# A change to a kernel

A Trainium2 kernel in raw Bass. Each change is traced through the code before it is run; then its result is given, and at the end why.

## The inputs

From the reference program:

~~~python
kernel_name = 'mk_seq_preln_d1_jaxref_r4_b75da5'
~~~

The reference program's inputs, by name, type and shape:

~~~text
L0_attn_x: float32 [4, 2048, 256]
L0_attn_Wq: float32 [256, 256]
L0_attn_bq: float32 [256]
L0_attn_Wk: float32 [256, 256]
L0_attn_bk: float32 [256]
L0_attn_Wv: float32 [256, 256]
L0_attn_bv: float32 [256]
L0_attn_Wo: float32 [256, 256]
L0_attn_bo: float32 [256]
L0_attn_prior_lambda: float32 []
L0_ffn_wqkv: float32 [2, 256, 1536]
L0_ffn_q_scale: float32 [2, 64]
L0_ffn_k_scale: float32 [2, 64]
L0_ffn_wo: float32 [2, 512, 256]
L0_ffn_ln_g: float32 [2, 256]
L0_ffn_ln_b: float32 [2, 256]
L0_ffn_w1: float32 [2, 256, 1364]
L0_ffn_b1: float32 [2, 1364]
L0_ffn_w2: float32 [2, 682, 256]
L0_ffn_b2: float32 [2, 256]
~~~

## The kernel

This version passes the check below. Parts that the changes do not touch are left out, as marked.

~~~python
from contextlib import ExitStack
import numpy as np
import concourse.bass as bass
from concourse import mybir
F32 = mybir.dt.float32
BF16 = mybir.dt.bfloat16
F32R = mybir.dt.float32r
ALU = mybir.AluOpType
ACT = mybir.ActivationFunctionType
X = mybir.AxisListType.X
NB, L, D = 4, 2048, 256
W = L // 128
NT = NB * W
EPS = 1e-5
HA, DA = 16, 16
# ... lines 16 to 23 stand in the diff
    def wait_ge(self, sem, value):
        if self.seen.get(sem, 0) < value:
            self.eng.wait_ge(sem, value)
            self.seen[sem] = value
class Count:
    def __init__(self, sem):
        self.sem, self.n = sem, 0
    def on(self, inst, by=1):
        inst.then_inc(self.sem, by)
        self.n += by
        return self.n
class Phase:
    def __init__(self, nc, tag):
        self.nc, self.tag, self.ctx, self.held = nc, tag, ExitStack(), []
    def sem(self, name):
        self.held.append(self.nc.alloc_semaphore(f"{self.tag}_{name}"))
        return self.held[-1]
    def close(self):
        self.nc.clear_and_free_semaphores(self.held)
        self.nc.all_engine_barrier()
        self.ctx.close()
    def sems(self, name, n):
        return [self.sem(f"{name}{i}") for i in range(n)]
    def sb(self, name, shape, dt=F32):
        return self.ctx.enter_context(self.nc.sbuf_tensor(f"{self.tag}_{name}", shape, dt))
# ... lines 49 to 65 left out
def windows(r0):
    a, e = max(r0 - BAND, 0), min(r0 - BAND + WIN, L)
    while a < e:
        z = min(e, (a // 512 + 1) * 512)
        yield a // 512, a % 512, a - (r0 - BAND), z - a
        a = z
# ... lines 72 to 86 stand in the diff
        while n in units:
            n += 1
        units[n] = what
        return n
    for b in range(NB):
        n0 = b * S
        if b:
            n = n0 + 2
# ... lines 95 to 116 stand in the diff
class Slots:
    def __init__(self):
        self.bank, self.n, self.held, self.turn = {}, [0] * 7, set(), 0
    def take(self, key, n_banks, hold=False):
        self.turn += 1
        while self.turn % n_banks in self.held:
            self.turn += 1
        i = self.turn % n_banks
        self.n[i] += 1
        self.bank[key] = (i, self.n[i])
        if hold:
            self.held.add(i)
    def drop(self, key):
        self.held.discard(self.bank[key][0])
HOLDS = ("project", "values", "out_project")
# ... lines 132 to 138 stand in the diff
        nonlocal n_hT
# ... lines 140 to 146 stand in the diff
            hT_end[n_hT] = what
        t.take(what, n_banks, what[0] in HOLDS)
    def rest(what):
        t.drop(what)
        if what[0] == "project":
            tick("proj", what)
        if what[0] == "out_project":
# ... lines 154 to 172 stand in the diff
        todo, later = later, []
        g1, qb = divmod(n + LEAD, W)
        p1 = n + LEAD < NS
        for c in range(2):
            if p1:
                t.take(("p1", g1, qb, c), 3)
        if after:
            rest(after)
# ... lines 181 to 196 stand in the diff
            t.take(what, 3)
    for what in later:
        t.take(what, 3)
    for w0 in range(0, W, 2):
        unit(("out_T", NB - 1, w0), 7)
        unit(("out_project", NB - 1, w0), 7)
        rest(("out_project", NB - 1, w0))
    return t.bank, before_main, ver, hT_end, count
def attention(nc, xs, x1, a):
# ... lines 206 to 214 stand in the diff
    xc = [sb(f"xc{i}", [128, 4, D]) for i in range(2)]
    hT = [sb(f"hT{i}", [128, 2, 512]) for i in range(2)]
    wt = {n: sb("w" + n, [128, 2, D]) for n in "qkvo"}
# ... lines 218 to 224 stand in the diff
    gw = sb("gw", [128, 512 + WIDE0 + 128])
    tmp = [sb(f"tmp{i}", [128, 512]) for i in range(2)]
    g1, g2 = tmp[0][0:96, 0:WIN], tmp[1][0:96, 0:WIN]
    osb = sb("osb", [128, 512])
    junk = sb("junk", [128, 512], BF16)
    sel = sb("sel", [96, 32], BF16)
    self32 = sb("self32", [96, 32])
    lam, lam4 = sb("lam", [128, 1]), sb("lam4", [128, 1])
    nh = sb("nh", [128, 4])
    st = sb("st", [128, 4, 6])
    mv, mv2 = sb("mv", [128, W, 2]), sb("mv2", [128, 4, 2])
# ... lines 236 to 244 stand in the diff
    po = ph.ps("po", [128, 512])
    banks = [x[:, :] for x in bank] + [wide[i][:, c:c + 512] for i in range(2) for c in (0, 512)]
    units = unit_steps()
    slot, before_main, ver, hT_end, count = attention_tables(units)
# ... lines 249 to 260 stand in the diff
    def x_in(key):
        k = where[key]
        return s_x[k % 2], 16 * (k // 2 + 1)
# ... lines 264 to 271 stand in the diff
            i, k = slot[key]
            if k > 1:
                pe.wait_ge(s_free[i], k - 1)
            if i > 2 and k == before_main[i] + 1:
# ... lines 276 to 289 stand in the diff
            pe.wait_ge(s_free[i], k)
            return hT[ver[what] % 2]
# ... lines 292 to 305 stand in the diff
                    m = eng.matmul(bk[:, i * D:i * D + D], src[:, cc, o:o + 128], wt["v"][:, cc, :], start=cc == 0, stop=cc == 1)
            m.then_inc(full, 1)
        def out_T(what):
            _, b, w0 = what
            bk, full = claim(what)
            i, k = slot["out", b * HA + HA - 1]
            pe.wait_ge(s_free[i], k)
            for i in range(2):
                for c in range(2):
                    m = eng.transpose(bk[:, c * 256 + i * 128:c * 256 + i * 128 + 128], at[:, w0 + i, c * 128:c * 128 + 128], ident[:, :])
            m.then_inc(full, 1)
        def out_project(what):
            _, b, w0 = what
            bk, full = claim(what)
            src = hT_in(what, ("out_T", b, w0))
            for i in range(2):
                o = ((w0 + i) % 4) * 128
                for c in range(2):
                    m = eng.matmul(bk[:, i * D:i * D + D], src[:, c, o:o + 128], wt["o"][:, c, :], start=c == 0, stop=c == 1)
            m.then_inc(full, 1)
        work = dict(turned=turned, project=project, values=values, out_T=out_T, out_project=out_project)
# ... lines 327 to 353 stand in the diff
                return
            kb = n % W
            for u in halves_of(n):
                m = None
# ... lines 358 to 362 left out
                if m:
                    m.then_inc(s_wide[u], 1)
        def pv(n):
            if not 0 <= n < NS:
                return
            g, kb = divmod(n, W)
            b, h = divmod(g, HA)
            i, k = slot["values", b, 3, 1]
            pe.wait_ge(s_free[i], k)
# ... lines 372 to 374 left out
                pe.wait_ge(s_osb, g)
            for j in range(4):
                m = eng.matmul(po[32 * j:32 * j + DA + 1, :], v[b % 2][:, kb, h, :], pr[(2 * n + j // 2) % NP][:, (j % 2) * 512:(j % 2) * 512 + 512],
                               start=kb == 0, stop=kb == W - 1, skip_group_check=True)
# ... lines 379 to 387 stand in the diff
            for s in range(4):
# ... lines 389 to 413 stand in the diff
                finish_T(("out", n // W - 1))
        finish_T(("out", NB * HA - 1))
        for w0 in range(0, W, 2):
            out_T(("out_T", NB - 1, w0))
# ... lines 418 to 430 stand in the diff
            eng.activation(hT[ver[what] % 2][:, :, half * 256:half * 256 + 256], banks[i].rearrange("p (c n) -> p c n", c=2),
                           ACT.Copy).then_inc(s_free[i], 1)
        def out_T(what):
            o = (what[2] % 4) * 128
            i, k = slot[what]
# ... lines 436 to 457 stand in the diff
                if n > 1:
# ... lines 459 to 490 stand in the diff
                if g:
                    i, k = slot["out", g - 1]
                    act.wait_ge(s_full[i], k)
                eng.activation(osb[:, :], po[:, :], ACT.Copy).then_inc(s_osb, 1)
        for w0 in range(0, W, 2):
            out_T(("out_T", NB - 1, w0))
    def vector(eng):
        dve = Queue(eng)
        step = Count(s_dve)
        n_xs, junk_of = [0], []
        def stats(what):
            _, b, j = what
            src = xc_of((b, "v", j))
            dve.wait_ge(*x_in((b, "v", j)))
            for i in range(4):
                t = eng.bn_stats(st[:, i, :], src[:, i, :])
            dve.wait_ge(s_dve, step.on(t))
            for i in range(4):
                t = eng.bn_aggr(mv[:, 4 * j + i, :], st[:, i, :])
# ... lines 510 to 532 stand in the diff
            if b > 1:
                dve.wait_ge(s_pv, S * (b - 1))
            dve.wait_ge(s_full[i], k)
            for w in range(2):
                t = eng.tensor_tensor(v[b % 2][:, 4 * j + 2 * half + w, :, 0:DA], banks[i][:, w * D:w * D + D].rearrange("p (h d) -> p h d", d=DA),
                                      brow["v"][:, :].rearrange("p (h d) -> p h d", d=DA), ALU.add)
            t.then_inc(s_free[i], 1)
        def out_project(what):
            _, b, w0 = what
# ... lines 542 to 545 left out
            dve.wait_ge(*x_in(chunk(what)))
            dve.wait_ge(s_full[i], k)
            eng.tensor_tensor(x2, banks[i].rearrange("p (w d) -> p w d", d=D), x2, ALU.add).then_inc(s_free[i], 1)
            dve.wait_ge(s_free[i], k)
            eng.tensor_tensor(x2, x2, brow["o"][:, :].unsqueeze(1).to_broadcast([128, 2, D]), ALU.add).then_inc(s_x1r, 1)
# ... lines 551 to 554 left out
            dve.wait_ge(s_dve, step.on(t))
            for w in range(2):
                t = eng.bn_aggr(mv2[:, i0 + w, :], st[:, w, :])
            dve.wait_ge(s_dve, step.on(t))
            eng.tensor_scalar(ve[:, 0:2], mv2[:, i0:i0 + 2, 1], EPS, None, ALU.add).then_inc(s_ve, 1)
        def second(what):
            _, b, w0 = what
            i0 = w0 % 4
            dve.wait_ge(s_rstd, count["rstd"][what])
# ... lines 564 to 567 left out
        def pass1(n, c):
            g, qb = divmod(n + LEAD, W)
            if g >= NB * HA:
                return
            i, k = slot["p1", g, qb, c]
            dve.wait_ge(s_full[i], k)
            o = 512 * c - 128 * qb
            if -512 - BAND < o < 128 + BAND:
                if junk_of:
                    dve.wait_ge(*junk_of.pop())
                junk_of.append((s_free[i], k))
                t = eng.tensor_tensor_reduce(junk[:, :], banks[i], gw[:, o + WIDE0:o + WIDE0 + 512], 1.0, 0.0, ALU.add, ALU.max, mx[g % 2][:, qb, c:c + 1])
            else:
                t = eng.tensor_reduce(mx[g % 2][:, qb, c:c + 1], banks[i], X, ALU.max)
            t.then_inc(s_free[i], 1)
            if (qb, c) == (W - 1, 3):
                dve.wait_ge(s_free[i], k)
                dve.wait_ge(s_dve, step.on(eng.tensor_reduce(nm[:, :], mx[g % 2][:, :, :], X, ALU.max, negate=True)))
                if g:
# ... lines 587 to 602 stand in the diff
            i, k = slot[what]
            z = banks[i].rearrange("p (s j e) -> p s j e", s=4, j=4)
            dve.wait_ge(s_full[i], k)
            if g:
                i2, k2 = slot["out", g - 1]
                dve.wait_ge(s_free[i2], k2)
            t = step.on(eng.reciprocal(rc[:, :, :], z[:, :, :, DA]))
            if b and h == 0:
                i2, k2 = slot["out_T", b - 1, W - 2]
                dve.wait_ge(s_full[i2], k2)
# ... lines 613 to 625 stand in the diff
                stats(("stats", 0, j + 1))
# ... lines 627 to 639 stand in the diff
                dve.wait_ge(s_dve, step.on(eng.tensor_copy(gp[2][:, :], g2)))
                for i in range(3):
                    t = eng.tensor_copy(mt[32 * i:32 * i + 32, :], gp[i][32 * i:32 * i + 32, :])
# ... lines 643 to 652 stand in the diff
            pass1(n, 1)
            if norm:
                second(norm)
                norm = None
            if after:
                rest[after[0]](after)
                norm = after if after[0] == "out_project" else None
# ... lines 660 to 671 stand in the diff
            if n > 1 and n % W == 1:
                finish_T(("out", n // W - 1))
        finish_T(("out", NB * HA - 1))
        for w0 in range(0, W, 2):
            if norm:
                second(norm)
            norm = ("out_project", NB - 1, w0)
            out_project(norm)
        second(norm)
    def gpsimd(eng):
        pool = Queue(eng)
        n_ve = [0]
        def rstd(dst, n):
            n_ve[0] += 1
# ... lines 686 to 696 stand in the diff
        t.then_inc(s_nh, 1)
        pool.wait_ge(s_nh, 1)
        rstd(rs[:, 0:4], 4)
# ... lines 700 to 707 stand in the diff
                if after[0] == "project":
                    project_lo(after)
                if after[0] == "out_project":
                    i0 = after[2] % 4
                    rstd(rs2[:, i0:i0 + 2], 2)
                after = None
            if n in units:
# ... lines 715 to 717 left out
                after = units[n] if units[n][0] in ("project", "out_project") else None
        for w0 in range(0, W, 2):
            rstd(rs2[:, w0 % 4:w0 % 4 + 2], 2)
    def sync(eng):
        sp = Queue(eng)
        n_xs = [0]
        def load(k):
            if k < len(chunks):
# ... lines 726 to 754 stand in the diff
            if w0 % 4 == 2:
                k = where[b, "o", w0 // 4]
                sp.wait_ge(s_x1r, n_xs[0])
                eng.dma_start(x1[b, (w0 - 2) * 128:(w0 + 2) * 128, :].rearrange("(w p) d -> p w d", p=128), xc[k % 2][:, :, :]).then_inc(s_x1[k % 2], 16)
        def second(what):
            _, b, w0 = what
            if w0 % 4 == 2:
                k = where[b, "o", w0 // 4]
                n_st = sum(1 for c in chunks[:k + 1] if c[1] == "o" and where[c] % 2 == k % 2)
                if k + 2 < len(chunks):
                    sp.wait_ge(s_x1[k % 2], 16 * n_st)
                    sp.wait_ge(s_xs, b * 8 + w0 // 2 + 1)
# ... lines 767 to 769 left out
        for n in "vqko":
            eng.dma_start(wt[n][:, :, :], a["w" + n].rearrange("(c p) n -> p c n", p=128)).then_inc(s_const, 16)
        for n in "qk":
            eng.dma_start(bias[n][:, :], a["b" + n]).then_inc(s_const, 16)
        for n in "vo":
            eng.dma_start(brow[n][:, :], a["b" + n].partition_broadcast(128)).then_inc(s_const, 16)
        eng.dma_start(lam[:, :], a["lam"].partition_broadcast(128)).then_inc(s_const, 16)
        eng.dma_start(gt[:, :], a["prior"]).then_inc(s_const, 16)
        eng.dma_start(self32[:, :], a["sel"]).then_inc(s_const, 16)
# ... lines 779 to 785 stand in the diff
        for n in range(-LEAD, NS + 1):
            if n in packs:
                pack(packs[n])
            if norm:
# ... lines 790 to 801 stand in the diff
            if norm:
                second(norm)
            norm = ("out_project", NB - 1, w0)
            store(norm)
        second(norm)
        for s in range(2):
            sp.wait_ge(s_x1[s], 16 * sum(1 for c in chunks if c[1] == "o" and where[c] % 2 == s))
# ... lines 809 to 815 left out
HL, DL = 8, 64
NEG = -3.3895313892515355e38
FC, FW = 6, 114
ROUNDS = [(0, 112), (112, 15)]
PASSES = ((0, 0), (0, 1), (1, 0))
def rotary():
    half = np.arange(0, DL, 2, dtype=np.float32)
# ... lines 823 to 841 left out
def shift_in(eng, xs, dst, sem, g):
    t = 4 * g
    up = xs[:, t:t + 4, 128:256]
    for p, n in ROUNDS:
        eng.dma_start(dst[p + 1:p + 1 + n, :, :], up[p:p + n, :, :]).then_inc(sem, 16)
    o = int(t % W == 0)
    eng.dma_start(dst[0:1, o:4, :], xs[127:128, t - 1 + o:t + 3, 128:256]).then_inc(sem, 16)
def local_layer(nc, xs, layer, a):
    ph = Phase(nc, f"l{layer}")
    sb = ph.sb
# ... lines 852 to 855 left out
    ident, identb = sb("ident", [128, 128]), sb("identb", [128, 128], BF16)
# ... lines 857 to 860 left out
    qk = sb("qk", [128, 2, HL, DL])
# ... lines 862 to 869 left out
    nm, sm, rc = ([sb(f"{n}{i}", [128, HL]) for i in range(2)] for n in ("nm", "sm", "rc"))
# ... lines 871 to 874 left out
    S = [ph.ps(f"S{i}", [128, 512]) for i in range(2)]
    R = [ph.ps(f"R{i}", [128, 512]) for i in range(2)]
    O = ph.ps("O", [128, 512])
    stage = [x[:, :, :, :].rearrange("p a h d -> p a (h d)") for x in (t1[0], t2)]
    mask32, wraw = sq[:, 0, :, :].rearrange("p h d -> p (h d)"), t1[1][:, :, :, :].rearrange("p a h d -> p (a h d)")
    wo_flat = [x[:, :, :].rearrange("p a n -> p (a n)") for x in wo]
    s_ident, s_cq, s_cw = ph.sem("ident"), ph.sems("cq", 2), ph.sem("cw")
    s_sh, s_z, s_tab = ph.sems("sh", 2), ph.sem("zero_row"), ph.sems("tab", 3)
    s_wqh, s_wql, s_woh, s_wol = ph.sem("wq_hi"), ph.sem("wq_lo"), ph.sem("wo_hi"), ph.sem("wo_lo")
    s_mask, s_kT0, s_idb, s_nh = ph.sem("mask"), ph.sem("kT_zero"), ph.sem("identb"), ph.sem("nh")
    s_xT, s_qkv, s_qkT, s_sim, s_pT, s_pv, s_out = (ph.sem(n) for n in ("xT", "qkv", "qkT", "sim", "pT", "pv", "out"))
    s_xh, s_xl, s_qk, s_v, s_sq = (ph.sem(n) for n in ("x_hi", "x_lo", "qk", "v", "squares"))
    s_qh, s_ql, s_kh, s_kl = (ph.sem(n) for n in ("q_hi", "q_lo", "k_hi", "k_lo"))
    s_max, s_exp, s_rc, s_norm = (ph.sem(n) for n in ("max", "exp", "recip", "normed"))
    s_pa, s_pd, s_oh, s_ol, s_res = (ph.sem(n) for n in ("pT_act", "pT_dve", "o_hi", "o_lo", "res"))
    s_prod, s_sqr, s_ss, s_inv, s_rot, s_ready, s_table = (ph.sem(n) for n in ("products", "sq_summed", "ss", "inverse", "rotated", "ready", "table"))
# ... lines 891 to 895 left out
    def tensor(eng):
        pe = Queue(eng)
        def x_T(t):
            g = t // 4
            src = [xs[:, t, 0:128], sh[g % 2][:, t % 4, :]]
# ... lines 901 to 987 left out
        def on(f, t, *args):
            if 0 <= t < NT:
                f(t, *args)
# ... lines 991 to 1011 left out
    def scalar(eng):
        act = Queue(eng)
        def x_hi(t):
# ... lines 1015 to 1017 left out
            eng.activation(hT[t % 2][0][:, :], G[0][:, 0:256], ACT.Copy).then_inc(s_xh, 1)
        def qkv(t, n):
            act.wait_ge(s_qkv, 3 * t + n + 1)
            if n < 2:
# ... lines 1022 to 1024 left out
                eng.activation(qk[:, n, :, :].rearrange("p h d -> p (h d)"), G[n][:, :], ACT.Copy).then_inc(s_qk, 1)
            else:
                if t > 3:
                    act.wait_ge(s_pv, 4 * (t - 4) + 4)
                eng.activation(v[t % 5][:, :], G[0][:, :], ACT.Copy).then_inc(s_v, 1)
        def squares(t):
# ... lines 1031 to 1034 left out
            eng.activation(sq[:, :, :, :], qk[:, :, :, :], ACT.Square).then_inc(s_sq, 1)
        def qk_hi(t, n):
            act.wait_ge(s_qkT, 2 * t + n + 1)
            if n == 0:
                if t > 1:
                    act.wait_ge(s_sim, 4 * (t - 2) + 4)
                eng.activation(qT[t % 2][0][:, :], T[:, :], ACT.Copy).then_inc(s_qh, 1)
# ... lines 1042 to 1048 left out
        def sim(t, pair):
# ... lines 1050 to 1054 left out
            for h in range(2):
                hh = 2 * pair + h
                dst = p[t % 2][:, hh, :, :].rearrange("p k n -> p (k n)") if w else p[t % 2][:, hh, 1, :]
                src = s[:, h * 256:h * 256 + 256] if w else z[:, h, 1, :]
# ... lines 1059 to 1072 left out
        def on(f, t, *args):
            if 0 <= t < NT:
                f(t, *args)
# ... lines 1076 to 1171 left out
        def on(f, t, *args):
            if 0 <= t < NT:
                f(t, *args)
# ... lines 1175 to 1230 left out
        def on(f, t, *args):
            if 0 <= t < NT:
                f(t, *args)
# ... lines 1234 to 1246 left out
    def sync(eng):
        sp = Queue(eng)
# ... lines 1249 to 1280 left out
def feed_forward(nc, xs, layer, last, x1, y, s_y, a):
    ph = Phase(nc, f"f{layer}")
    sb = ph.sb
    NG = NT // 4
    w1, w2 = [sb(f"w1{i}", [128, 2, 2 * FC * FW], F32R) for i in range(2)], [sb(f"w2{i}", [FW, FC, D], F32R) for i in range(2)]
    r1, r2 = sb("r1", [128, 2, 2 * FC * FW]), sb("r2", [FW, FC, D])
# ... lines 1287 to 1289 left out
    ident = sb("ident", [128, 128])
# ... lines 1291 to 1293 left out
    mv, ve, rs = ([sb(f"{n}{i}", [128, 4, w]) for i in range(2)] for n, w in (("mv", 2), ("ve", 1), ("rs", 1)))
# ... lines 1295 to 1304 left out
    s_sh, s_z, s_x = ph.sems("sh", 3), ph.sem("zero_row"), ph.sems("x", 2)
    s_ident, s_c1, s_cw, s_nh = ph.sem("ident"), ph.sem("c1"), ph.sem("cw"), ph.sem("nh")
    s_w1h, s_w1l, s_w2h, s_w2l = ph.sem("w1_hi"), ph.sem("w1_lo"), ph.sem("w2_hi"), ph.sem("w2_lo")
    s_bias, s_b1 = ph.sem("bias"), ph.sem("b1")
    s_st, s_ve, s_rs, s_norm, s_T, s_hh, s_hl = (ph.sem(n) for n in ("stats", "var", "rstd", "normed", "turned", "h_hi", "h_lo"))
# ... lines 1310 to 1315 left out
    def tensor(eng):
        pe = Queue(eng)
        def turned(g, i):
            pe.wait_ge(s_ident, 16)
            pe.wait_ge(s_norm, 4 * g + i + 1)
            if i == 0 and g:
                pe.wait_ge(s_hl, 2 * g)
            for c in range(2):
                m = eng.transpose(T[c][:, i * 128:i * 128 + 128], hn[i][:, c * 128:c * 128 + 128], ident[:, :])
            m.then_inc(s_T, 1)
# ... lines 1326 to 1401 left out
    def vector(eng):
# ... lines 1403 to 1416 left out
        def normal(g, i):
            s, t = g % 2, 4 * g + i
            dve.wait_ge(s_rs, g + 1)
            if g:
                dve.wait_ge(s_T, t - 3)
            for c, src in enumerate((xs[:, t, 0:128], sh[g % 3][:, i, :])):
                n = eng.tensor_scalar(hn[i][:, c * 128:c * 128 + 128], src, mv[s][:, i, 0:1], rs[s][:, i, :], ALU.subtract, ALU.mult)
            n.then_inc(s_norm, 1)
# ... lines 1425 to 1476 left out
    def gpsimd(eng):
# ... lines 1478 to 1483 left out
        def rstd(g):
# ... lines 1485 to 1503 left out
    def sync(eng):
        sp = Queue(eng)
# ... lines 1506 to 1510 left out
        def store(g):
            b, w = divmod(4 * g, W)
            sp.wait_ge(s_all, 4 * g + 4)
            eng.dma_start(y[b, w * 128:w * 128 + 512, :].rearrange("(w p) d -> p w d", p=128), xs[:, 4 * g:4 * g + 4, :]).then_inc(s_y, 16)
# ... lines 1515 to 1540 left out
def program(nc, a, y):
    x1 = nc.dram_tensor("x1", [NB, L, D], F32, kind="Internal").ap()
    with nc.sbuf_tensor("xs", [128, NT, D], F32) as xs, nc.semaphore("stored") as s_y:
# ... lines 1544 to 1547 left out
def kernel(**inputs):
# ... lines 1549 to 1555 left out
    qs, ks = i["ffn_q_scale"], i["ffn_k_scale"]
# ... lines 1557 to 1559 left out
        prior=prior(), wide=wide_prior(), sel=np.concatenate([np.eye(32, dtype=np.float32)] * 3), ident=np.eye(128, dtype=np.float32),
# ... lines 1561 to 1573 left out
~~~

## The check

Each version is built for the chip and then run in the instruction-level simulator with its race detector on. The run must end, and the outputs must be finite and agree with the reference within bounds. A version can fail by a data race, a semaphore race, a deadlock, NaN or inf, wrong values, a read of memory that it has not written, or a refusal by the build. The simulator fills memory that was never written with NaN and refuses most reads of bytes that still belong to an earlier tile. The race detector takes semaphore waits and drains, with what follows from them, as order. Queue order serves between TensorE's matmuls and transposes, except in the row-tile case below; on another engine it does not order a compute instruction's write after an earlier compute instruction's read, whatever the distance. It also counts as data races, when nothing orders them, two engines on one PSUM bank and 32-partition quadrant, reads included; two matmuls from different row tiles of one tiling mode into one bank and quadrant; and two Pool instructions in which different Q7 cores both read or both write the same 16 partitions, the cores being counted from each operand's start partition. A wait on an engine's compute instruction covers its earlier compute instructions. Most reads of SBUF or PSUM bytes last written under another tensor's name are refused, padding included.

## Change 1, to the kernel above

~~~diff
--- before.py
+++ after.py
@@ -16,8 +16,8 @@
 BAND = 59
 WIN = 32 + 2 * BAND
 WIDE0 = 512
-QPART = [0, 1, 2, 0, 1, 0]
-KPART = [0, 0, 0, 1, 1, 2]
+QPART = [0, 0, 1]
+KPART = [0, 1, 0]
 class Queue:
     def __init__(self, eng):
         self.eng, self.seen = eng, {}
@@ -72,15 +72,18 @@
 LEAD = W + 3
 S = HA * W
 NS = NB * S
+ROWS = 3 * DA
 def load_chunks():
     out = [(0, "v", j) for j in range(4)]
     for b in range(NB):
         if b:
             out += [(b - 1, "o", j) for j in range(4)]
-        out += [(b, 1, j) for j in range(4)]
         if b + 1 < NB:
-            out += [(b + 1, "v", j) for j in range(4)] + [(b + 1, 0, j) for j in range(4)]
+            out += [(b + 1, "v", j) for j in range(4)]
     return out + [(NB - 1, "o", j) for j in range(4)]
+def chunk_units(b, j):
+    return ([("turned", b, j, half) for half in range(2)] + [("values", b, j, half) for half in range(2)]
+            + [("project", b, c, j, n) for c in range(2) for n in "qk"])
 def unit_steps():
     units = {}
     def plan(n, *what):
@@ -95,22 +98,13 @@
             for w0 in range(0, W, 2):
                 n = plan(n, "out_T", b - 1, w0)
                 n = plan(n, "out_project", b - 1, w0)
-        n = n0 + 85
-        for j in range(4):
-            for what in (("turned", b, 1, j, 0), ("turned", b, 1, j, 1), ("project", b, 1, j, "q"), ("project", b, 1, j, "k")):
-                n = plan(n, *what)
-        assert n <= n0 + 101
         if b + 1 < NB:
-            n = n0 + 114
+            n = n0 + 32
             for j in range(4):
-                n = plan(n, "stats", b + 1, j) + 2
-                for what in (("turned", b + 1, "v", j, 0), ("turned", b + 1, "v", j, 1), ("values", b + 1, j, 0), ("values", b + 1, j, 1)):
-                    n = plan(n + 1, *what)
-            n = n0 + 213
-            for j in range(4):
-                for what in (("turned", b + 1, 0, j, 0), ("turned", b + 1, 0, j, 1), ("project", b + 1, 0, j, "q"), ("project", b + 1, 0, j, "k")):
-                    n = plan(n, *what)
-            assert n <= n0 + 229
+                n = plan(n, "stats", b + 1, j) + 3
+                for what in chunk_units(b + 1, j):
+                    n = plan(n + 3, *what) + 1
+            assert n <= n0 + 222
     return units
 def halves_of(n):
     return (1, 0) if n % W < W // 2 else (0, 1)
@@ -132,7 +126,7 @@
 def attention_tables(units):
     t = Slots()
     ver, hT_end, n_hT = {}, {}, 0
-    count = {k: {} for k in ("normed", "proj", "rstd", "ve")}
+    count = {k: {} for k in ("normed", "proj", "rstd")}
     def tick(kind, key):
         count[kind][key] = len(count[kind]) + 1
     def unit(what, n_banks):
@@ -140,7 +134,7 @@
         if what[0] == "stats":
             tick("rstd", what)
             return
-        if (what[0] == "turned" and what[4] == 0) or (what[0] == "out_T" and what[2] % 4 == 0):
+        if (what[0] == "turned" and what[3] == 0) or (what[0] == "out_T" and what[2] % 4 == 0):
             n_hT += 1
         ver[what] = n_hT
         if what[0] in HOLDS:
@@ -154,19 +148,18 @@
             tick("rstd", what)
     tick("rstd", ("stats", 0, 0))
     for half in range(2):
-        tick("normed", ("turned", 0, "v", 0, half))
+        tick("normed", ("turned", 0, 0, half))
     for j in range(4):
-        for half in range(2):
-            unit(("turned", 0, "v", j, half), 7)
-        held = [("values", 0, j, half) for half in range(2)] + [("project", 0, 0, j, n) for n in "qk"]
-        for what in held:
+        of_chunk = chunk_units(0, j)
+        for what in of_chunk:
             unit(what, 7)
         if j < 3:
             tick("rstd", ("stats", 0, j + 1))
             for half in range(2):
-                tick("normed", ("turned", 0, "v", j + 1, half))
-        for what in held:
-            rest(what)
+                tick("normed", ("turned", 0, j + 1, half))
+        for what in of_chunk:
+            if what[0] in HOLDS:
+                rest(what)
     before_main = list(t.n)
     after, todo, later = None, [], []
     for n in range(-LEAD, NS + 1):
@@ -181,16 +174,15 @@
             after = None
         if n + 1 in units and units[n + 1][0] == "turned":
             tick("normed", units[n + 1])
-        if p1:
-            t.take(("p1", g1, qb, 2), 3)
         if n in units:
             unit(units[n], 3)
             if units[n][0] in HOLDS:
                 after = units[n]
-        if p1:
-            t.take(("p1", g1, qb, 3), 3)
-            if qb == W - 1:
-                later.append(("rows", g1))
+        for c in range(2, 4):
+            if p1:
+                t.take(("p1", g1, qb, c), 3)
+        if p1 and qb == W - 1:
+            later.append(("rows", g1))
         if n > 0 and n % W == 0:
             later.append(("out", n // W - 1))
         for what in todo:
@@ -206,9 +198,10 @@
     ph = Phase(nc, "a")
     sb = ph.sb
     at = xs[:, (NB - 1) * W:NB * W, :]
-    parts = {"q": sb("qs", [128, 3, L], BF16), "k": sb("ks", [128, 3, L], BF16)}
-    qp = [sb(f"qp{i}", [128, L], BF16) for i in range(3)]
-    kp = [sb(f"kp{i}", [128, L], BF16) for i in range(3)]
+    parts = {n: nc.dram_tensor(n + "_parts", [NB, 2, 2, 128, L], F32, kind="Internal").ap() for n in "qk"}
+    stage = [sb(f"stage{i}", [128, 2, 512], F32R) for i in range(2)]
+    qp = [sb(f"qp{i}", [128, L], F32R) for i in range(2)]
+    kp = [sb(f"kp{i}", [128, L], F32R) for i in range(2)]
     v = [sb(f"v{i}", [128, W, HA, DA + 1]) for i in range(2)]
     NP = 4
     pr = [sb(f"pr{i}", [128, 1024]) for i in range(NP)]
@@ -218,7 +211,6 @@
     bias = {n: sb("b" + n, [128, 2]) for n in "qk"}
     brow = {n: sb("r" + n, [128, D]) for n in "vo"}
     ident = sb("ident", [128, 128])
-    identb = sb("identb", [128, 128], BF16)
     gt = sb("gt", [96, WIN])
     gp = [sb(f"gp{i}", [96, WIN], BF16) for i in range(3)]
     mt = sb("mt", [96, WIN], BF16)
@@ -236,9 +228,9 @@
     rs, rs2 = sb("rs", [128, W]), sb("rs2", [128, 4])
     ve = sb("ve", [128, 4])
     mx = [sb(f"mx{i}", [128, W, 4]) for i in range(2)]
-    nm, r1 = sb("nm", [128, W]), sb("r1", [128, W])
-    pk = sb("pk", [128, 3, W], BF16)
-    row = sb("row", [48, 128], BF16)
+    nm = sb("nm", [128, W])
+    pk = sb("pk", [128, 2, W], F32R)
+    row = sb("row", [32, 128], F32R)
     rc = sb("rc", [128, 4, 4])
     bank = [ph.ps(f"b{i}", [128, 512]) for i in range(3)]
     wide = [ph.ps(f"w{i}", [128, 1024]) for i in range(2)]
@@ -249,12 +241,12 @@
     chunks = load_chunks()
     where = {c: k for k, c in enumerate(chunks)}
     packs = {16 * (g - 2) + (7 if g % 8 == 0 else 1): g for g in range(2, NB * HA)}
-    s_const, s_row = ph.sem("const"), ph.sems("row", 3)
-    s_x, s_x1, s_pack = ph.sems("x", 2), ph.sems("x1", 2), ph.sems("pack", 3)
+    s_const, s_row = ph.sem("const"), ph.sems("row", 4)
+    s_x, s_x1, s_pack = ph.sems("x", 2), ph.sems("x1", 2), ph.sems("pack", 4)
     s_full, s_free = ph.sems("full", 7), ph.sems("free", 7)
     s_wide, s_exp = ph.sems("wide", 2), ph.sems("exp", 2)
     s_pv, s_osb = ph.sem("pv"), ph.sem("osb")
-    s_hi, s_mid, s_lo = ph.sem("proj_hi"), ph.sem("proj_mid"), ph.sem("proj_lo")
+    s_whole, s_lo, s_part = ph.sem("proj_whole"), ph.sem("proj_lo"), ph.sems("parts_stored", 2)
     s_ve, s_rstd, s_norm = ph.sem("ve"), ph.sem("rstd"), ph.sem("normed")
     s_pk, s_x1r, s_xs = ph.sem("pk"), ph.sem("x1_ready"), ph.sem("xs_normed")
     s_dve, s_setup, s_nh, s_ones = ph.sem("dve_step"), ph.sem("setup"), ph.sem("nh"), ph.sem("ones")
@@ -264,8 +256,10 @@
     def xc_of(key):
         return xc[where[key] % 2]
     def chunk(what):
-        return (what[1], "o", what[2] // 4) if what[0] == "out_project" else what[1:4]
-    CONST, PACK = 16 * 13, 16 * 12
+        return (what[1], "o", what[2] // 4)
+    def operands(g):
+        return qp[g // 2 % 2], kp[g // 2 % 2], 64 * (g % 2)
+    CONST, PACK = 16 * 13, 16 * 6
     def tensor(eng):
         pe = Queue(eng)
         def claim(key):
@@ -276,14 +270,14 @@
                 pe.wait_ge(s_exp[(i - 3) // 2], NS)
             return banks[i], s_full[i]
         def turned(what):
-            _, b, kind, j, half = what
+            _, b, j, half = what
             bk, full = claim(what)
             pe.wait_ge(s_const, CONST)
             pe.wait_ge(s_norm, count["normed"][what])
             for i in (2 * half, 2 * half + 1):
                 for c in range(2):
                     m = eng.transpose(bk[:, c * 256 + (i % 2) * 128:c * 256 + (i % 2) * 128 + 128],
-                                      xc_of((b, kind, j))[:, i, c * 128:c * 128 + 128], ident[:, :])
+                                      xc_of((b, "v", j))[:, i, c * 128:c * 128 + 128], ident[:, :])
             m.then_inc(full, 1)
         def hT_in(what, half_key):
             i, k = slot[half_key]
@@ -292,14 +286,14 @@
         def project(what):
             _, b, c, j, n = what
             bk, full = claim(what)
-            src = hT_in(what, ("turned", b, "v" if (b, c) == (0, 0) else c, j, 1))
+            src = hT_in(what, ("turned", b, j, 1))
             for cc in range(2):
                 m = eng.matmul(bk, wt[n][:, cc, c * 128:c * 128 + 128], src[:, cc, :], start=cc == 0, stop=cc == 1)
             m.then_inc(full, 1)
         def values(what):
             _, b, j, half = what
             bk, full = claim(what)
-            src = hT_in(what, ("turned", b, "v", j, 1))
+            src = hT_in(what, ("turned", b, j, 1))
             for i in range(2):
                 o = (2 * half + i) * 128
                 for cc in range(2):
@@ -327,27 +321,26 @@
         def pass1(n, c):
             g, qb = divmod(n + LEAD, W)
             if g < NB * HA:
-                s = g % 3
+                q, k, r = operands(g)
                 bk, full = claim(("p1", g, qb, c))
-                pe.wait_ge(s_pack[s], PACK * (g // 3 + 1))
-                eng.matmul(bk, qp[s][0:96, qb * 128:qb * 128 + 128], kp[s][0:96, c * 512:c * 512 + 512], start=True, stop=True).then_inc(full, 1)
-        def pass2(n, u):
+                pe.wait_ge(s_pack[g % 4], PACK * (g // 4 + 1))
+                eng.matmul(bk, q[r:r + ROWS, qb * 128:qb * 128 + 128], k[r:r + ROWS, c * 512:c * 512 + 512], start=True, stop=True).then_inc(full, 1)
+        def pass2(n, u, c):
             g, kb = divmod(n, W)
             if not 0 <= n < NS:
                 return
-            s = g % 3
-            pe.wait_ge(s_row[s], 48 * (g // 3 + 1))
+            q, k, r = operands(g)
+            pe.wait_ge(s_row[g % 4], 32 * (g // 4 + 1))
             if n:
                 pe.wait_ge(s_exp[u], n)
             else:
                 pe.wait_ge(s_free[3 + 2 * u], before_main[3 + 2 * u])
                 pe.wait_ge(s_free[4 + 2 * u], before_main[4 + 2 * u])
-                pe.wait_ge(s_setup, 3)
-            banded = [w for q in range(4) for w in windows(kb * 128 + 32 * q) if w[0] // 2 == u]
-            for c in range(2):
-                m = eng.matmul(wide[u][:, c * 512:c * 512 + 512], kp[s][0:99, kb * 128:kb * 128 + 128],
-                               qp[s][0:99, u * 1024 + c * 512:u * 1024 + c * 512 + 512], start=True, stop=True, skip_group_check=True)
-            if not banded:
+                pe.wait_ge(s_setup, 2)
+            banded = [w for i in range(4) for w in windows(kb * 128 + 32 * i) if w[0] // 2 == u]
+            m = eng.matmul(wide[u][:, c * 512:c * 512 + 512], k[r:r + ROWS + 2, kb * 128:kb * 128 + 128],
+                           q[r:r + ROWS + 2, u * 1024 + c * 512:u * 1024 + c * 512 + 512], start=True, stop=True, skip_group_check=True)
+            if c == 1 and not banded:
                 m.then_inc(s_wide[u], 1)
         def band(n):
             if not 0 <= n < NS:
@@ -379,9 +372,8 @@
             m.then_inc(s_pv, 1)
         def rows_T(what):
             bk, full = claim(what)
-            pe.wait_ge(s_setup, 1)
             pe.wait_ge(s_pk, what[1] + 1)
-            eng.transpose(bk.bitcast(BF16)[0:48, 0:128], pk[:, :, :].rearrange("p a b -> p (a b)"), identb[:, :]).then_inc(full, 1)
+            eng.transpose(bk[0:32, 0:128], pk[:, :, :].rearrange("p a b -> p (a b)").bitcast(F32), ident[:, :]).then_inc(full, 1)
         def finish_T(what):
             bk, full = claim(what)
             pe.wait_ge(s_osb, what[1] + 1)
@@ -389,25 +381,21 @@
                 m = eng.transpose(bk[:, s * 128:s * 128 + 128], osb[:, s * 128:s * 128 + 128], ident[:, :])
             m.then_inc(full, 1)
         for j in range(4):
-            for half in range(2):
-                turned(("turned", 0, "v", j, half))
-            for half in range(2):
-                values(("values", 0, j, half))
-            for n in "qk":
-                project(("project", 0, 0, j, n))
+            for what in chunk_units(0, j):
+                work[what[0]](what)
         pe.wait_ge(s_ones, 1)
         pe.wait_ge(s_nh, 2)
         for n in range(-LEAD, NS + 1):
-            pass1(n, 0)
-            pass2(n, halves_of(n)[0])
-            pass1(n, 1)
-            pass2(n, halves_of(n)[1])
-            pass1(n, 2)
+            for c in range(2):
+                pass1(n, c)
+                pass2(n, halves_of(n)[0], c)
+            if n in units and units[n][0] in work:
+                work[units[n][0]](units[n])
+            for c in range(2):
+                pass1(n, c + 2)
+                pass2(n, halves_of(n)[1], c)
             band(n)
             pv(n - 1)
-            if n in units and units[n][0] in work:
-                work[units[n][0]](units[n])
-            pass1(n, 3)
             if n + LEAD - 1 < NS and (n + LEAD) % W == 0 and n > -LEAD:
                 rows_T(("rows", (n + LEAD) // W - 1))
             if n > 1 and n % W == 1:
@@ -418,13 +406,12 @@
             out_project(("out_project", NB - 1, w0))
     def scalar(eng):
         act = Queue(eng)
-        packed = [0]
         def hT_free(what):
             if ver[what] > 2:
                 i, k = slot[hT_end[ver[what] - 2]]
                 act.wait_ge(s_full[i], k)
         def turned(what):
-            half = what[4]
+            half = what[3]
             i, k = slot[what]
             hT_free(what)
             act.wait_ge(s_full[i], k)
@@ -436,22 +423,16 @@
             hT_free(what)
             act.wait_ge(s_full[i], k)
             eng.activation(hT[ver[what] % 2][:, :, o:o + 256], banks[i].rearrange("p (c n) -> p c n", c=2), ACT.Copy).then_inc(s_free[i], 1)
-        def parts_free():
-            for s in range(3):
-                n_packs = (packed[0] - s + 2) // 3
-                if n_packs > 0:
-                    act.wait_ge(s_pack[s], PACK * n_packs)
-        def project_hi(what):
+        def project(what):
             _, b, c, j, n = what
             i, k = slot[what]
-            parts_free()
+            m = count["proj"][what]
             act.wait_ge(s_full[i], k)
-            eng.activation(parts[n][:, 0, j * 512:j * 512 + 512], banks[i], ACT.Identity, bias=bias[n][:, c:c + 1]).then_inc(s_hi, 1)
-        def project_mid(what):
-            _, b, c, j, n = what
-            i, k = slot[what]
-            act.wait_ge(s_free[i], k)
-            eng.activation(parts[n][:, 1, j * 512:j * 512 + 512], tmp[(count["proj"][what] - 1) % 2][:, :], ACT.Copy).then_inc(s_mid, 1)
+            if m > 2:
+                act.wait_ge(s_lo, m - 2)
+                act.wait_ge(s_part[(m - 1) % 2], 16 * ((m - 1) // 2))
+            eng.activation(tmp[(m - 1) % 2][:, :], banks[i], ACT.Identity, bias=bias[n][:, c:c + 1]).then_inc(s_whole, 1)
+            eng.activation(stage[(m - 1) % 2][:, 0, :], banks[i], ACT.Identity, bias=bias[n][:, c:c + 1]).then_inc(s_free[i], 1)
         def pass2(n, u):
             if 0 <= n < NS:
                 act.wait_ge(s_wide[u], n + 1)
@@ -459,32 +440,16 @@
                     act.wait_ge(s_pv, n - 1)
                 eng.activation(pr[(2 * n + u) % NP][:, :], wide[u][:, :], ACT.Exp, scale=0.25).then_inc(s_exp[u], 1)
         act.wait_ge(s_const, CONST)
+        work = dict(turned=turned, out_T=out_T, project=project)
         for j in range(4):
-            for half in range(2):
-                turned(("turned", 0, "v", j, half))
-            for n in "qk":
-                project_hi(("project", 0, 0, j, n))
-            for n in "qk":
-                project_mid(("project", 0, 0, j, n))
-        packed[0] = 2
-        after = None
+            for what in chunk_units(0, j):
+                if what[0] in work:
+                    work[what[0]](what)
         for n in range(-LEAD, NS + 1):
-            if n in packs:
-                packed[0] = packs[n] + 1
-            pass2(n, halves_of(n)[0])
-            if after:
-                project_mid(after)
-                after = None
-            pass2(n, halves_of(n)[1])
-            if n in units:
-                what = units[n]
-                if what[0] == "turned":
-                    turned(what)
-                if what[0] == "out_T":
-                    out_T(what)
-                if what[0] == "project":
-                    project_hi(what)
-                    after = what
+            for u in halves_of(n):
+                pass2(n, u)
+            if n in units and units[n][0] in work:
+                work[units[n][0]](units[n])
             if n > 0 and n % W == 0:
                 g = n // W - 1
                 act.wait_ge(s_pv, n)
@@ -510,23 +475,14 @@
             dve.wait_ge(s_dve, step.on(t))
             eng.tensor_scalar(ve[:, :], mv[:, 4 * j:4 * j + 4, 1], EPS, None, ALU.add).then_inc(s_ve, 1)
         def normal(what):
-            _, b, kind, j, half = what
-            x = xc_of((b, kind, j))
+            _, b, j, half = what
+            x = xc_of((b, "v", j))
             dve.wait_ge(s_rstd, count["rstd"]["stats", b, j])
-            dve.wait_ge(*x_in((b, kind, j)))
+            dve.wait_ge(*x_in((b, "v", j)))
             for i in (2 * half, 2 * half + 1):
                 w = 4 * j + i
                 t = eng.tensor_scalar(x[:, i, :], x[:, i, :], mv[:, w, 0:1], rs[:, w:w + 1], ALU.subtract, ALU.mult)
             t.then_inc(s_norm, 1)
-        def project(what):
-            _, b, c, j, n = what
-            i, k = slot[what]
-            m = count["proj"][what]
-            dve.wait_ge(s_hi, m)
-            if m > 2:
-                dve.wait_ge(s_lo, m - 2)
-            eng.scalar_tensor_tensor(tmp[(m - 1) % 2][:, :], banks[i], bias[n][:, c:c + 1], parts[n][:, 0, j * 512:j * 512 + 512],
-                                     ALU.add, ALU.subtract).then_inc(s_free[i], 1)
         def values(what):
             _, b, j, half = what
             i, k = slot[what]
@@ -587,16 +543,14 @@
                     i, k = slot["rows", g - 1]
                     dve.wait_ge(s_full[i], k)
                 dve.wait_ge(s_dve, step.on(eng.tensor_copy(pk[:, 0, :], nm[:, :])))
-                dve.wait_ge(s_dve, step.on(eng.tensor_tensor(r1[:, :], nm[:, :], pk[:, 0, :], ALU.subtract)))
-                dve.wait_ge(s_dve, step.on(eng.tensor_copy(pk[:, 1, :], r1[:, :])))
-                eng.tensor_tensor(pk[:, 2, :], r1[:, :], pk[:, 1, :], ALU.subtract).then_inc(s_pk, 1)
+                eng.tensor_tensor(pk[:, 1, :], nm[:, :], pk[:, 0, :].bitcast(F32), ALU.subtract).then_inc(s_pk, 1)
         def rows_T(what):
             g = what[1]
             i, k = slot[what]
             dve.wait_ge(s_full[i], k)
             if g:
-                dve.wait_ge(s_row[(g - 1) % 3], 48 * ((g - 1) // 3 + 1))
-            eng.tensor_copy(row[:, :], banks[i].bitcast(BF16)[0:48, 0:128]).then_inc(s_free[i], 1)
+                dve.wait_ge(s_row[(g - 1) % 4], 32 * ((g - 1) // 4 + 1))
+            eng.tensor_copy(row[:, :], banks[i][0:32, 0:128]).then_inc(s_free[i], 1)
         def finish_T(what):
             g = what[1]
             b, h = divmod(g, HA)
@@ -613,13 +567,14 @@
             dve.wait_ge(s_dve, t)
             eng.tensor_tensor(at[:, :, h * DA:h * DA + DA].rearrange("p (j s) d -> p s j d", s=4), z[:, :, :, 0:DA],
                               rc[:, :, :].unsqueeze(3).to_broadcast([128, 4, 4, DA]), ALU.mult).then_inc(s_free[i], 1)
-        rest = dict(project=project, values=values, out_project=out_project)
-        for i in range(3):
-            t = eng.memset(kp[i][96:99, :], 1.0)
+        rest = dict(values=values, out_project=out_project)
+        for i in range(2):
+            for r in (32, 96):
+                eng.memset(kp[i][r:r + 32, :].bitcast(F32), 1.0)
         eng.memset(po[:, :], 0.0).then_inc(s_ones, 1)
         stats(("stats", 0, 0))
         for half in range(2):
-            normal(("turned", 0, "v", 0, half))
+            normal(("turned", 0, 0, half))
         dve.wait_ge(s_const, CONST)
         for j in range(4):
             if j < 3:
@@ -627,13 +582,12 @@
             for half in range(2):
                 values(("values", 0, j, half))
             if j == 1:
-                eng.tensor_copy(identb[:, :], ident[:, :])
-                eng.tensor_copy(sel[:, :], self32[:, :]).then_inc(s_setup, 1)
+                eng.tensor_copy(sel[:, :], self32[:, :])
                 dve.wait_ge(s_dve, step.on(eng.tensor_scalar(lam4[:, :], lam[:, :], 4.0, None, ALU.mult)))
                 eng.tensor_scalar(gw[:, :], gw[:, :], lam4[:, :], None, ALU.mult).then_inc(s_setup, 1)
                 dve.wait_ge(s_dve, step.on(eng.tensor_scalar(gt[:, :], gt[:, :], lam4[0:96, :], None, ALU.mult)))
                 dve.wait_ge(s_dve, step.on(eng.tensor_copy(gp[0][:, :], gt[:, :])))
-                dve.wait_ge(s_lo, 2)
+                dve.wait_ge(s_lo, count["proj"]["project", 0, 1, 0, "k"])
                 dve.wait_ge(s_dve, step.on(eng.tensor_tensor(g1, gt[:, :], gp[0][:, :], ALU.subtract)))
                 dve.wait_ge(s_dve, step.on(eng.tensor_copy(gp[1][:, :], g1)))
                 dve.wait_ge(s_dve, step.on(eng.tensor_tensor(g2, g1, gp[1][:, :], ALU.subtract)))
@@ -643,10 +597,8 @@
                 t.then_inc(s_setup, 1)
             if j < 3:
                 for half in range(2):
-                    normal(("turned", 0, "v", j + 1, half))
-            for n in "qk":
-                project(("project", 0, 0, j, n))
-        dve.wait_ge(s_setup, 3)
+                    normal(("turned", 0, j + 1, half))
+        dve.wait_ge(s_setup, 2)
         after = norm = None
         for n in range(-LEAD, NS + 1):
             pass1(n, 0)
@@ -660,12 +612,12 @@
                 after = None
             if n + 1 in units and units[n + 1][0] == "turned":
                 normal(units[n + 1])
-            pass1(n, 2)
             if n in units:
                 if units[n][0] == "stats":
                     stats(units[n])
                 if units[n][0] in rest:
                     after = units[n]
+            pass1(n, 2)
             pass1(n, 3)
             if n + LEAD - 1 < NS and (n + LEAD) % W == 0 and n > -LEAD:
                 rows_T(("rows", (n + LEAD) // W - 1))
@@ -686,11 +638,12 @@
             pool.wait_ge(s_ve, n_ve[0])
             eng.tensor_tensor(dst, ve[:, 0:n], nh[:, 0:n], ALU.pow).then_inc(s_rstd, 1)
         def project_lo(what):
-            _, b, c, j, n = what
             m = count["proj"][what]
-            d = parts[n][:, :, j * 512:j * 512 + 512]
-            pool.wait_ge(s_mid, m)
-            eng.tensor_tensor(d[:, 2, :], tmp[(m - 1) % 2][:, :], d[:, 1, :], ALU.subtract).then_inc(s_lo, 1)
+            i, k = slot[what]
+            z = stage[(m - 1) % 2]
+            pool.wait_ge(s_whole, m)
+            pool.wait_ge(s_free[i], k)
+            eng.tensor_tensor(z[:, 1, :], tmp[(m - 1) % 2][:, :], z[:, 0, :].bitcast(F32), ALU.subtract).then_inc(s_lo, 1)
         eng.memset(nh[:, :], -0.5).then_inc(s_nh, 1)
         for i in range(2):
             t = eng.memset(v[i][:, :, :, DA:DA + 1], 1.0)
@@ -700,8 +653,9 @@
         for j in range(4):
             if j < 3:
                 rstd(rs[:, 4 * j + 4:4 * j + 8], 4)
-            for n in "qk":
-                project_lo(("project", 0, 0, j, n))
+            for what in chunk_units(0, j):
+                if what[0] == "project":
+                    project_lo(what)
         after = None
         for n in range(-LEAD, NS + 1):
             if after:
@@ -726,29 +680,39 @@
                 b, _, j = chunks[k]
                 eng.dma_start(xc[k % 2][:, :, :], a["x"][b, j * 512:j * 512 + 512, :].rearrange("(w p) d -> p w d", p=128)).then_inc(s_x[k % 2], 16)
         def turned(what):
-            if what[4] == 1:
+            _, b, j, half = what
+            if half == 1:
                 i, k = slot[what]
-                if where[what[1:4]] + 2 < len(chunks):
+                if where[b, "v", j] + 2 < len(chunks):
                     sp.wait_ge(s_full[i], k)
-                load(where[what[1:4]] + 2)
+                load(where[b, "v", j] + 2)
+        def project(what):
+            _, b, c, j, n = what
+            m = count["proj"][what]
+            sp.wait_ge(s_lo, m)
+            eng.dma_start(parts[n][b, c, :, :, j * 512:j * 512 + 512].rearrange("t p n -> p t n"), stage[(m - 1) % 2][:, :, :].bitcast(F32)).then_inc(s_part[(m - 1) % 2], 16)
+        def free(g):
+            if g > 3:
+                sp.wait_ge(s_wide[1], (g - 3) * W)
         def pack(g):
             b, h = divmod(g, HA)
-            s, r0 = g % 3, 16 * (h % 8)
-            sp.wait_ge(s_lo, count["proj"]["project", b, h // 8, 3, "k"])
-            if g > 2:
-                sp.wait_ge(s_wide[1], (g - 2) * W)
-            for n, dst, order in (("q", qp[s], QPART), ("k", kp[s], KPART)):
+            q, k, r = operands(g)
+            r0 = 16 * (h % 8)
+            m = count["proj"]["project", b, h // 8, 3, "k"]
+            sp.wait_ge(s_part[0], 16 * ((m + 1) // 2))
+            sp.wait_ge(s_part[1], 16 * (m // 2))
+            free(g)
+            for n, dst, order in (("q", q, QPART), ("k", k, KPART)):
                 for j, p in enumerate(order):
-                    eng.dma_start(dst[16 * j:16 * j + 16, :], parts[n][r0:r0 + 16, p, :]).then_inc(s_pack[s], 16)
+                    eng.dma_start(dst[r + 16 * j:r + 16 * j + 16, :].bitcast(F32), parts[n][b, h // 8, p, r0:r0 + 16, :]).then_inc(s_pack[g % 4], 16)
         def rows_T(what):
             g = what[1]
-            s = g % 3
             i, k = slot[what]
+            q, _, r = operands(g)
             sp.wait_ge(s_free[i], k)
-            if g > 2:
-                sp.wait_ge(s_wide[1], (g - 2) * W)
-            for p in range(3):
-                eng.dma_start(qp[s][96 + p:97 + p, :], row[16 * p:16 * p + 16, :]).then_inc(s_row[s], 16)
+            free(g)
+            for p in range(2):
+                eng.dma_start(q[r + ROWS + p:r + ROWS + p + 1, :].bitcast(F32), row[16 * p:16 * p + 16, :].bitcast(F32)).then_inc(s_row[g % 4], 16)
         def store(what):
             _, b, w0 = what
             n_xs[0] += 1
@@ -779,7 +743,11 @@
         eng.dma_start(gw[:, :], a["wide"]).then_inc(s_const, 16)
         eng.dma_start(ident[:, :], a["ident"]).then_inc(s_const, 16)
         for j in range(4):
-            turned(("turned", 0, "v", j, 1))
+            turned(("turned", 0, j, 1))
+            for what in chunk_units(0, j):
+                if what[0] == "project":
+                    project(what)
+        sp.wait_ge(s_ones, 1)
         pack(0)
         pack(1)
         after = norm = None
@@ -790,12 +758,16 @@
                 second(norm)
                 norm = None
             if after:
-                store(after)
-                norm, after = after, None
+                if after[0] == "project":
+                    project(after)
+                else:
+                    store(after)
+                    norm = after
+                after = None
             if n in units:
                 if units[n][0] == "turned":
                     turned(units[n])
-                after = units[n] if units[n][0] == "out_project" else None
+                after = units[n] if units[n][0] in ("project", "out_project") else None
             if n + LEAD - 1 < NS and (n + LEAD) % W == 0 and n > -LEAD:
                 rows_T(("rows", (n + LEAD) // W - 1))
         for w0 in range(0, W, 2):
~~~

### Trace

1. Inventory, in diff order.
 - QPART/KPART go from six parts to three. ROWS = 48.
 - load_chunks keeps only "v" and "o" chunks. chunk_units gives turned×2, values×2, project×4 per chunk.
 - unit_steps starts next-batch units at n0+32.
 - attention_tables follows the new order, with count without "ve".
 - parts moves to DRAM. New SBUF stage[2]; qp/kp become two F32R tiles each; identb and r1 are dropped; pk and row become F32R.
 - Semaphores: s_row×4, s_pack×4, s_whole, s_part×2; s_hi and s_mid are gone.
 - PE: operands(g), K of 48 and 50 rows, new interleave, fp32 rows_T.
 - ACT: project writes tmp and stage[.][:,0].
 - DVE: project removed, pk two parts, kp memsets, setup block altered.
 - Pool: project_lo writes stage[.][:,1].
 - SP: project store, pack and rows_T rewritten.

2. Space. Per partition, removed: parts 2·3·2048·2 = 24576, qp/kp 6·4096 = 24576, plus identb. Added: stage 2·4096 = 8192, qp/kp 4·8192 = 32768. The sum falls by about 8 KiB, so no space refusal.

3. Schedule. Units for b+1 start at n0+32; each chunk spans 3 + 8·4 = 35 steps, ending near n0+172, under the assert's 222. out_T and out_project fill n0+2..n0+17, clear of it. The first pack of the next batch, g=16, comes at n = 16·14+7 = 231, after the last project store.

4. Operand slots. g uses qp[g//2%2] at row 64·(g%2), a depth of four. Does pack(4) overwrite g=0 too early? `sp.wait_ge(s_wide[1], (g - 3) * W)` gives 16, reached by g=0's kb=15 on u=1. For kb=15 halves_of returns (0, 1), so u=0 went earlier on the PE queue. Closed by that wait.

5. Rows 48 and 49 of k must be 1. The memset covers partitions 32..63 and 96..127, and pack later overwrites 32..47 and 96..111. Ordered? The po memset increments s_ones after them, and `sp.wait_ge(s_ones, 1)` stands before pack(0). A 32-partition start at 32 or 96 is aligned. q's rows 48 and 49 come from rows_T on s_row, 32 per turn, matching `32 * (g // 4 + 1)`. All 50 rows read are written.

6. Products: QPART [0,0,1] with KPART [0,1,0] gives hi·hi + hi·lo + lo·hi. The row term's two parts meet ones. The sum is formed as intended.

7. Parts stores. In count order, project m alternates stage and s_part. Can two stores in flight share one semaphore? ACT's m waits `s_part[(m - 1) % 2], 16 * ((m - 1) // 2)`; m=3 waits 16, m=15 waits 112, so each stage's earlier stores have landed before another can be issued. pack for c=0, b=0 uses m=14: both at 112. Correct.

8. stage and tmp between ACT and Pool. ACT writes tmp (s_whole), then stage part 0 (s_free[i]); Pool waits both, subtracts and raises s_lo; SP stores after s_lo. ACT's reuse at m>2 waits s_lo ≥ m-2. Sound inside this trio.

9. But tmp has a second user: `g1, g2 = tmp[0][0:96, 0:WIN], tmp[1][0:96, 0:WIN]`, written and read by DVE in the j == 1 setup block. In the version before, the next writer of tmp was DVE's own project, queued after the block. Now the writer is ACT. The DVE wait is `dve.wait_ge(s_lo, count["proj"]["project", 0, 1, 0, "k"])`; counts for chunk 0 are q0=1, k0=2, q1=3, k1=4, so it waits for 4. That protects tmp from m=1..4. What protects g1 from m=5?

10. ACT at m=5, ("project",0,0,1,"q"), writes tmp[(5-1)%2] = tmp[0]. Its waits are s_full of its slot, s_lo ≥ 3 and s_part[0] ≥ 32. None names s_setup or s_dve. s_lo ≥ 3 comes from Pool without the setup block.

11. Could s_full bring the order through PE? The slots with seven banks: chunk 0 takes turned 1,2; values 3,4; projects 5,6,0,1. Chunk 1 takes turned 2,3; values 4,5; projects 6,0,1,2. m=5 sits in bank 6, whose earlier user is m=2, freed by ACT. PE before it claims bank 3 and bank 4 (values 0,0, freed by DVE at j=0) and bank 5 (m=1, freed by ACT). turned(0,1,·) waits s_norm from normals that DVE issued at the end of j=0. So everything m=5 needs from DVE lies before the setup block.

12. Through Pool or SP? Pool at j=1 needs s_ve for stats(0,2), which DVE issues at the top of j=1, also before the block. In the start-up loop, SP's own wait for an x load names only `s_full` of a turned unit. No chain runs from g1's write or last read to ACT's m=5.

13. Reverse direction: DVE could be ordered after m=5 only by s_lo ≥ 5 or a wait on s_whole; it waits 4. Hence DVE's `tensor_tensor(g1, gt, gp[0], SUB)` into tmp[0] and its later reads are concurrent with ACT's `activation(tmp[(m - 1) % 2][:, :], ...)`. The same holds for g2 in tmp[1] with m=6. The pair overlaps on partitions 0..95, columns 0..149. Depending on timing, gp[1]/gp[2] or the lo part of q would also be spoiled.

14. Remaining places. s_setup now has two increments (gw, mt), and both waits say 2; sel's copy precedes them on DVE and is covered. rows_T transposes 32 columns of pk as F32 with ident, 32 rows out, copied as [0:32]. pass1 banks are reclaimed through s_free and wide through s_exp, so matmuls of opposite parity (rows 0 and 64) into one bank are separated by a reader. The band matmul lines are left out, so their row tile beside a 50-row pass2 at row 64 cannot be judged.

15. Weighing. The build seems to find legal shapes, though the Trainium skill does not say how a builder treats F32 bitcasts of F32R tiles. The certain fault is in the setup of batch 0: two engines, ACT and DVE, write tmp[0] with nothing between them. It stands on every schedule since the order is absent from the waits, and precedes any output comparison. A data race is forecast.

Verdict before the run: it fails with a data race (chance of passing: 6 in 100).

### Result

The version failed with a data race.

~~~text
RaceCondition: Single-core race (core 0)
WRITE(a_tmp0) without proper synchronization with prior op WRITE(a_tmp0) which is Activation instruction #13, but this WRITE is only synchronized with Activation instructions through #12.
Prior Instruction I-24946 : ACT Activation wait:S[a_parts_stored0]>=32 out=[dt.float32@a_tmp0_set:[[512, 128], [1, 512]]] in=[dt.float32@a_w1_set+512:[[1024, 128], [1, 512]], dt.float32@a_bq_set:[[2, 128], [1, 1]], 1, 0] func=ActivationFunctionType.Identity  update:S[a_proj_whole]++1
Current Instruction I-30670 : DVE TensorTensor wait:S[a_proj_lo]>=4 out=[dt.float32@a_tmp0_set:[[512, 96], [1, 150]]] in=[dt.float32@a_gt_set:[[150, 96], [1, 150]], dt.bfloat16@a_gp0_set:[[150, 96], [1, 150]]] op=AluOpType.subtract  update:S[a_dve_step]++1
~~~

## Trying a fix

Steps 9 to 13 found this fault. The current write, DVE's `TensorTensor` with its wait for `a_proj_lo` at 4, is `g1` in `a_tmp0`; the prior one, `Activation` #13 waiting for `a_parts_stored0` at 32, is m=5. The repair must separate `g1` and `g2` from `tmp`.

~~~diff
--- before.py
+++ after.py
@@ -217,5 +217,5 @@
     gw = sb("gw", [128, 512 + WIDE0 + 128])
     tmp = [sb(f"tmp{i}", [128, 512]) for i in range(2)]
-    g1, g2 = tmp[0][0:96, 0:WIN], tmp[1][0:96, 0:WIN]
+    g1, g2 = sb("g1", [96, WIN])[:, :], sb("g2", [96, WIN])[:, :]
     osb = sb("osb", [128, 512])
     junk = sb("junk", [128, 512], BF16)
~~~

With buffers of their own, `g1` and `g2` touch only DVE, whose `s_dve` waits order their writes and reads; `tmp` is left to ACT and Pool, ordered by `s_whole` and `s_lo`. The cost is 2 · 150 · 4 = 1200 bytes per partition, against about 8 KiB that the change released. No wait or count moves. The main risk is a fault in the main loop that this one hid, above all the left-out band matmuls beside the 50-row products at row 64. Chance of passing: 77 in 100.

The patched version passed the check.

The run confirms that separate buffers for `g1` and `g2` remove the race and that no second fault hid behind it in the check; the patched version was not run on a chip. It cures the fault for 1200 bytes per partition and keeps the whole change. The "must" before the patch is too strong. With the shared bytes kept, a wait of the setup block for `s_lo` at 8 would put the block after m=5 to m=8, and m=9 needs the norms that DVE issues after the block; that repair was not run. `dve.wait_ge(s_lo, count["proj"]["project", 0, 1, 0, "k"])` guarded the shared bytes and is now more order than needed.

## Why change 1 failed

The deciding rule is the check's: semaphore waits and drains, with what follows from them, count as order between engines. Before the change DVE wrote `tmp` itself, and its next `project` stood behind the `s_dve` waits of the setup block. The architecture page of the Trainium skill calls unsynchronised access by independent engines a real hazard, so a chip is exposed too: the prior pieces or the lo part can be spoiled (not run).

The trace in hindsight. The forecast was right, by the true cause. Steps 9 to 11 decided it, and the message bears them out, down to bank 6 as the source (`a_w1` from column 512).

Step 13 is false in "only by s_lo ≥ 5 or a wait on s_whole": a wait on `s_free[6]` ≥ 2 or `s_part[0]` ≥ 48 would also order DVE after m=5. The printed block has neither, so the finding stands. The pair of g2 and m=6 is not named by the message.

Step 14 left the band row tiles open because their lines are left out, and step 15 left the F32R bitcasts open. The patched version passed with both unchanged, which settles them for the check, not for a chip.

To carry over. When a change moves the writes of a scratch buffer to another engine, list every alias of that buffer and check that waits or drains, or what follows from them, put each write of the new writer before or after each borrower's accesses to the same bytes. This includes the first write after the count the borrower waits for.
